# A change to a kernel

A Trainium2 kernel in Tile for eight cores. Each change is traced through the code before it is run; then its result is given, and at the end why.

## The kernel

This version passes the check below.

~~~python
import math
import concourse.bass as bass
import concourse.tile as tile
from concourse import mybir
F32 = mybir.dt.float32
BF16 = mybir.dt.bfloat16
F16 = mybir.dt.float16
U32 = mybir.dt.uint32
ALU = mybir.AluOpType
ACT = mybir.ActivationFunctionType
AX = mybir.AxisListType
LNEXP = "natural_log_exp_and_others"
SILU = "silu_and_others"
def input_shard_spec():
    return {"L0_attn_x": (("core_a", "core_b", "hbm"), None, None)}
def kernel(tc, ins, outs):
    nc = tc.nc
    V, S, G, T, SP = nc.vector, nc.scalar, nc.gpsimd, nc.tensor, nc.sync
    with (
        tc.tile_pool(name="sb", bufs=1) as sb,
        tc.tile_pool(name="hp", bufs=4) as hp,
        tc.tile_pool(name="wk", bufs=2) as wk,
        tc.tile_pool(name="ps", bufs=1, space=bass.MemoryType.PSUM) as ps,
        tc.manual_schedule(engines={mybir.EngineType.Activation, mybir.EngineType.SP}),
    ):
        def st(shape, dt, name):
            return sb.tile(shape, dt, name=name)
        def big():
            return ps.tile([128, 4, 256], F32, name="psA", tag="A", bufs=2)
        def mid(shape=(128, 2, 256), dt=F32):
            return ps.tile(list(shape), dt, name="psB", tag="B", bufs=2)
        def row(n):
            return ins[n].rearrange("(o i) -> o i", o=1)
        xb = st([128, 2, 128], BF16, "xb")
        SP.dma_start(out=xb[:], in_=ins["L0_attn_x"][0].rearrange("(p j) d -> p j d", j=2))
        S.preload_act_table_set(LNEXP)
        w1raw = st([128, 9, 512], BF16, "w1raw")
        w2 = st([128, 9, 512], BF16, "w2")
        wr1 = st([128, 32], BF16, "wr1")
        def load_w1(a, b):
            SP.dma_start(out=w1raw[:, a:b, :], in_=ins["L0_ffn_We1"][a:b].rearrange("e d i -> d e i"))
        def load_w2(a, b):
            SP.dma_start(out=w2[:, a:b, :], in_=ins["L0_ffn_We2"][a:b].rearrange("e (p c) n -> p e (c n)", c=4))
        load_w1(0, 1)
        SP.dma_start(out=wr1[:], in_=ins["L0_ffn_Wr1"][:, :])
        load_w1(1, 3)
        load_w2(0, 2)
        load_w1(3, 5)
        load_w2(2, 4)
        load_w1(5, 7)
        load_w2(4, 6)
        load_w1(7, 8)
        SP.dma_start(out=w1raw[:, 8, :], in_=ins["L0_ffn_Ws1"][:, :])
        load_w2(6, 8)
        SP.dma_start(out=w2[:, 8, :], in_=ins["L0_ffn_Ws2"].rearrange("(p c) n -> p (c n)", c=4))
        vecs = st([8, 128], BF16, "vecs")
        w_in = st([128, 256], BF16, "w_in")
        SP.dma_start(out=w_in[:], in_=ins["L0_attn_W_in"][:, :])
        cwb = st([128, 3, 128], BF16, "cwb")
        SP.dma_start(out=cwb[:], in_=ins["L0_attn_conv_w"].rearrange("k o d -> (o k) d").partition_broadcast(128))
        for i, n in enumerate(("L0_attn_gamma", "L0_attn_beta", "L0_attn_conv_b", "L0_attn_b_dt", "L0_attn_A",
                               "L0_attn_D_skip", "L1_ffn_mu_r", "L1_ffn_mu_k")):
            SP.dma_start(out=vecs[i:i + 1, :], in_=row(n))
        wcat = st([128, 112], BF16, "wcat")
        SP.dma_start(out=wcat[:, 0:64], in_=ins["L0_attn_W_xp"][:, :])
        SP.dma_start(out=wcat[:, 64:80], in_=ins["L0_attn_W_Bg"][:, :])
        SP.dma_start(out=wcat[:, 96:112], in_=ins["L0_attn_W_Cg"][:, :])
        wup = st([112, 128], BF16, "wup")
        SP.dma_start(out=wup[0:64, :], in_=ins["L0_attn_W_dt"][:, :])
        SP.dma_start(out=wup[64:80, :], in_=ins["L0_attn_W_Bp"][:, :])
        SP.dma_start(out=wup[96:112, :], in_=ins["L0_attn_W_Cp"][:, :])
        w_out = st([128, 128], BF16, "w_out")
        SP.dma_start(out=w_out[:], in_=ins["L0_attn_W_out"][:, :])
        lw = st([128, 5, 128], BF16, "lw")
        for i, n in enumerate(("L1_ffn_W_r", "L1_ffn_W_k", "L1_ffn_W_v", "L1_attn_Wv", "L1_attn_Wo")):
            SP.dma_start(out=lw[:, i, :], in_=ins[n][:, :])
        spl = st([64, 128], BF16, "spl")
        SP.dma_start(out=spl[:], in_=ins["L1_attn_splat_positions"][:, :])
        vec2 = st([2, 64], BF16, "vec2")
        SP.dma_start(out=vec2[0:1, :], in_=row("L1_attn_splat_log_scales"))
        SP.dma_start(out=vec2[1:2, :], in_=row("L1_attn_splat_amplitudes"))
        idf = st([128, 128], F32, "idf")
        G.memset(idf[:], 0.0)
        G.affine_select(out=idf[:], in_=idf[:], compare_op=ALU.not_equal, fill=1.0, base=0,
                        pattern=[[-1, 128]], channel_multiplier=1)
        idh = st([128, 128], F16, "idh")
        V.tensor_copy(idh[:], idf[:])
        trk = st([128, 128], BF16, "trk")
        V.tensor_scalar(trk[:], idf[:], idf[:, 127:128], None, ALU.subtract)
        idb = st([128, 128], BF16, "idb")
        V.tensor_copy(idb[:], idf[:])
        xnT_F = [st([128, 256], F16, f"xnTF{i}") for i in range(2)]
        rh = [st([33, 256], F32, f"rh{i}") for i in range(2)]
        G.memset(xnT_F[0][:], 1.0)
        G.memset(rh[0][:], 1.0)
        NB = 2
        b1c = st([128, NB, 4], F32, "b1c")
        G.dma_start(out=b1c[:], in_=ins["L0_ffn_be1"][0:NB].rearrange("e (p c) -> p e c", c=4))
        br1 = st([32, 1], F32, "br1")
        G.dma_start(out=br1[:], in_=ins["L0_ffn_br1"].rearrange("(i o) -> i o", o=1))
        wr2 = st([33, 8], F32, "wr2")
        G.dma_start(out=wr2[0:32, :], in_=ins["L0_ffn_Wr2"][:, :])
        G.dma_start(out=wr2[32:33, :], in_=row("L0_ffn_br2"))
        w1 = st([128, 9, 512], F16, "w1")
        G.dma_start(out=w1[127:128, 0:8, :], in_=ins["L0_ffn_be1"].rearrange("(o e) i -> o e i", o=1))
        G.dma_start(out=w1[127:128, 8, :], in_=row("L0_ffn_bs1"))
        b2 = st([9, 128], F16, "b2")
        G.dma_start(out=b2[0:8, :], in_=ins["L0_ffn_be2"][:, :])
        G.dma_start(out=b2[8:9, :], in_=row("L0_ffn_bs2"))
        iota8 = st([128, 8], F32, "iota8")
        for e in range(8):
            G.memset(iota8[:, e:e + 1], float(e))
        ec = st([128, 2, 8], F32, "ec")
        G.memset(ec[:], math.e)
        ech = st([128, 2], F32, "ech")
        G.memset(ech[:], math.exp(0.5))
        b2d = st([9, 128], F16, "b2d")
        G.tensor_scalar(b2d[:], b2[:], 2.0, 0.0, ALU.mult, ALU.add)
        G.memset(xnT_F[1][:], 1.0)
        G.memset(rh[1][:], 1.0)
        ones = st([128, 128], F32, "ones")
        G.memset(ones[:], 1.0)
        onesh = st([128, 64], F16, "onesh")
        G.memset(onesh[:], 1.0)
        def stats(x, name):
            mv = st([128, 2, 2], F32, name + "mv")
            for j in range(2):
                bs = wk.tile([128, 6], F32, name="bs", tag="bs")
                V.bn_stats(bs[:], x[:, j, :])
                V.bn_aggr(mv[:, j, :], bs[:])
            return mv
        eps1 = st([128, 2], F32, "eps1")
        V.memset(eps1[:, 0:1], 1e-5)
        V.memset(eps1[:, 1:2], 1e-10)
        def rstd_of(mv, name, a=1.0, which=0):
            r = st([128, 2], F32, name + "rs")
            S.activation(r[:], mv[:, :, 1], ACT.Ln, bias=eps1[:, which:which + 1], scale=a)
            S.activation(r[:], r[:], ACT.Exp, scale=-0.5)
            return r
        def normalize(x, mv, r, dt, name):
            xn = st([128, 2, 128], dt, name + "xn")
            for j in range(2):
                V.tensor_scalar(xn[:, j, :], x[:, j, :], mv[:, j, 0:1], r[:, j:j + 1], ALU.subtract, ALU.mult)
            return xn
        def transpose2(xn, dt):
            ident = idh if dt == F16 else idf
            p = mid((128, 2, 128), dt)
            for j in range(2):
                T.transpose(p[:, j, :], xn[:, j, :], ident[:])
            return p
        def tview(ap):
            return ap.rearrange("q (p j) -> q j p", j=2)
        def derive_w1(e):
            p = mid((128, 512))
            T.matmul(p[:], trk[:], w1raw[:, e, :], start=True, stop=True)
            V.tensor_copy(w1[0:127, e, :], p[0:127, :])
        def moe(x, idx, first):
            nm = f"F{idx}"
            mv = stats(x, nm)
            r = rstd_of(mv, nm)
            S.preload_act_table_set(SILU)
            xn = normalize(x, mv, r, F16, nm)
            p = transpose2(xn, F16)
            pf = p[:].rearrange("q j t -> q (j t)")
            xnT = xnT_F[idx]
            xnP = st([128, 256], F16, nm + "xnP")
            V.tensor_copy(xnP[:], pf)
            V.tensor_copy(xnT[0:127, :], pf[0:127])
            pr = mid((32, 256))
            T.matmul(pr[:], wr1[:], xnP[:], start=True, stop=True)
            V.tensor_scalar(rh[idx][0:32, :], pr[:], br1[:], 0.0, ALU.add, ALU.max)
            pl = mid((128, 2, 8))
            for j in range(2):
                T.matmul(pl[:, j, :], rh[idx][:, j * 128:(j + 1) * 128], wr2[:], start=True, stop=True)
            lg = st([128, 2, 8], F32, nm + "lg")
            V.tensor_copy(lg[:], pl[:])
            m8 = st([128, 2, 8], F32, nm + "m8")
            i8 = st([128, 2, 8], U32, nm + "i8")
            for j in range(2):
                V.max(m8[:, j, :], lg[:, j, :])
            dd = st([128, 2, 8], F32, nm + "dd")
            V.tensor_tensor(dd[:], m8[:], m8[:, :, 0:1].broadcast_to([128, 2, 8]), ALU.subtract)
            ex = st([128, 2, 8], F32, nm + "ex")
            G.tensor_tensor(ex[:], ec[:], dd[:], ALU.pow)
            for j in range(2):
                V.max_index(i8[:, j, :], m8[:, j, :], lg[:, j, :])
            i8f = st([128, 2, 2], F32, nm + "i8f")
            V.tensor_copy(i8f[:], i8[:, :, 0:2])
            sm = st([128, 2], F32, nm + "sm")
            V.reduce_sum(sm[:], ex[:], axis=AX.X)
            V.reciprocal(sm[:], sm[:])
            q = st([128, 2], F32, nm + "q")
            V.scalar_tensor_tensor(q[:], ex[:, :, 1], 1.0, sm[:], ALU.subtract, ALU.mult)
            G.tensor_tensor(q[:], ech[:], q[:], ALU.pow)
            wsel = st([128, 2, 2], F32, nm + "wsel")
            V.tensor_scalar(wsel[:, 0, :], q[:], 1.0, 2.0, ALU.add, ALU.mult)
            V.reciprocal(wsel[:, 0, :], wsel[:, 0, :])
            V.tensor_scalar(wsel[:, 1, :], wsel[:, 0, :], -1.0, 0.5, ALU.mult, ALU.add)
            wg = st([128, 2, 9], F32, nm + "wg")
            wg2 = st([128, 2, 8], F32, nm + "wg2")
            G.memset(wg[:, :, 8:9], 0.5)
            for j in range(2):
                G.tensor_scalar(wg[:, j, 0:8], iota8[:], i8f[:, j, 0:1], wsel[:, 0, j:j + 1], ALU.is_equal, ALU.mult)
                G.tensor_scalar(wg2[:, j, :], iota8[:], i8f[:, j, 1:2], wsel[:, 1, j:j + 1], ALU.is_equal, ALU.mult)
            G.tensor_tensor(wg[:, :, 0:8], wg[:, :, 0:8], wg2[:], ALU.add)
            acc = st([128, 2, 128], F32, nm + "acc")
            wgT = st([9, 2, 128], F16, nm + "wgT")
            for e in range(9):
                cols = first and e < NB
                if first and not cols:
                    derive_w1(e)
                pa = big()
                for c in range(4):
                    lw_ = (w1raw if cols else w1)[:, e, :].rearrange("q (p c) -> q c p", c=4)[:, c, :]
                    T.matmul(pa[:, c, :], lw_, (xnP if cols else xnT)[:], start=True, stop=True)
                h = hp.tile([128, 4, 256], F16, name="h", tag="h")
                if cols:
                    for c in range(4):
                        S.activation(h[:, c, :], pa[:, c, :], ACT.Silu, bias=b1c[:, e, c:c + 1])
                else:
                    S.activation(h[:], pa[:], ACT.Silu)
                py = ps.tile([128, 2, 128], F32, name="psY", tag="Y", bufs=2)
                if e == 8:
                    pw = mid((9, 2, 128))
                    for j in range(2):
                        T.transpose(pw[:, j, :], wg[:, j, :], idf[:])
                    V.tensor_copy(wgT[:], pw[:])
                for j in range(2):
                    if e == 8:
                        T.matmul(py[:, j, :], wgT[:, j, :], b2d[:], start=True, stop=False)
                    for c in range(4):
                        T.matmul(py[:, j, :], h[:, c, j * 128:(j + 1) * 128], w2[:, e, c * 128:(c + 1) * 128],
                                 start=(c == 0 and e < 8), stop=(c == 3))
                for j in range(2):
                    V.scalar_tensor_tensor(acc[:, j, :], py[:, j, :], 0.5 if e == 8 else wg[:, j, e:e + 1],
                                           (x if e == 0 else acc)[:, j, :], ALU.mult, ALU.add)
            S.preload_act_table_set(LNEXP)
            return acc
        x1 = moe(xb, 0, True)
        pv = mid((128, 16), BF16)
        T.transpose(pv[:, 0:8], vecs[0:8, :], idb[0:8, 0:8])
        vt = st([128, 8], F32, "vt")
        V.tensor_copy(vt[:], pv[:, 0:8])
        gamma, beta, convb, bdt, Acol, Dcol, mur, muk = [vt[:, i:i + 1] for i in range(8)]
        winf = st([128, 128], F32, "winf")
        G.tensor_copy(winf[:], w_in[:, 128:256])
        wconv = st([128, 3, 128], F32, "wconv")
        for k in range(3):
            G.tensor_tensor(wconv[:, k, :], w_in[:, 0:128], cwb[:, k, :], ALU.mult)
        woutf = st([128, 128], F32, "woutf")
        G.tensor_copy(woutf[:], w_out[:])
        pc = mid((112, 128), BF16)
        T.transpose(pc[0:80, :], wcat[:, 0:80], idb[:])
        T.transpose(pc[96:112, :], wcat[:, 96:112], idb[:])
        wcatT = st([112, 128], BF16, "wcatT")
        V.tensor_copy(wcatT[0:80, :], pc[0:80, :])
        V.tensor_copy(wcatT[96:112, :], pc[96:112, :])
        wdbc = st([128, 3, 128], F32, "wdbc")
        for i, (a, b) in enumerate(((0, 64), (64, 80), (96, 112))):
            pm = mid((128, 128))
            T.matmul(pm[:], wcatT[a:b, :], wup[a:b, :], start=True, stop=True)
            V.tensor_copy(wdbc[:, i, :], pm[:])
        xT = st([128, 258], F32, "AxT")
        G.memset(xT[:, 0:1], 0.0)
        G.memset(xT[:, 257:258], 0.0)
        mv = stats(x1, "A")
        r2 = rstd_of(mv, "A2", 1.0 + 1e-5, 1)
        r = rstd_of(mv, "A")
        S.preload_act_table_set(SILU)
        xn = normalize(x1, mv, r2, F32, "A")
        p = transpose2(xn, F32)
        V.tensor_scalar(tview(xT[:, 1:257]), p[:], gamma, beta, ALU.mult, ALU.add)
        px = mid((128, 256))
        for k in range(3):
            T.matmul(px[:], wconv[:, k, :], xT[:, k:k + 256], start=(k == 0), stop=(k == 2))
        pz = mid((128, 256))
        T.matmul(pz[:], winf[:], xT[:, 1:257], start=True, stop=True)
        xa = st([128, 256], F32, "xa")
        S.activation(xa[:], px[:], ACT.Silu, bias=convb)
        sz = st([128, 256], F32, "sz")
        S.activation(sz[:], pz[:], ACT.Silu)
        S.preload_act_table_set(LNEXP)
        pd = big()
        for i in range(3):
            T.matmul(pd[:, i, :], wdbc[:, i, :], xa[:], start=True, stop=True)
        ab = st([128, 256], F32, "ab")
        V.tensor_scalar(ab[:], pd[:, 0, :], bdt, 40.0, ALU.add, ALU.min)
        S.activation(ab[:], ab[:], ACT.Exp)
        S.activation(ab[:], ab[:], ACT.Ln, bias=1.0)
        dl = st([128, 256], F32, "dl")
        V.scalar_tensor_tensor(dl[:], pd[:, 0, :], bdt, ab[:], ALU.add, ALU.max)
        dA = st([128, 256], F32, "dA")
        S.activation(dA[:], dl[:], ACT.Exp, scale=Acol)
        u = st([128, 256], F32, "u")
        V.tensor_tensor(u[:], pd[:, 1, :], xa[:], ALU.mult)
        V.tensor_tensor(u[:], u[:], dl[:], ALU.mult)
        hs = st([128, 256], F32, "hs")
        V.tensor_tensor_scan(hs[:], dA[:], u[:], 0.0, ALU.mult, ALU.add)
        cs = st([128, 256], F32, "cs")
        V.tensor_tensor(cs[:], pd[:, 2, :], sz[:], ALU.mult)
        xd = st([128, 256], F32, "xd")
        V.scalar_tensor_tensor(xd[:], xa[:], Dcol, sz[:], ALU.mult, ALU.mult)
        base = st([128, 2, 128], F32, "Abase")
        for j in range(2):
            V.tensor_scalar(base[:, j, :], x1[:, j, :], mv[:, j, 0:1], r[:, j:j + 1], ALU.subtract, ALU.mult)
        G.tensor_tensor(base[:], base[:], x1[:], ALU.add)
        V.tensor_tensor(hs[:], hs[:], cs[:], ALU.mult)
        po = mid((128, 2, 128))
        for j in range(2):
            T.matmul(po[:, j, :], tview(xd[:])[:, j, :], woutf[:], start=True, stop=False)
            T.matmul(po[:, j, :], tview(hs[:])[:, j, :], woutf[:], start=False, stop=True)
        x2 = st([128, 2, 128], F32, "x2")
        V.tensor_tensor(x2[:], base[:], po[:], ALU.add)
        for e in range(NB):
            derive_w1(e)
        x3 = moe(x2, 1, False)
        mu1 = st([128, 2], F32, "mu1")
        V.tensor_scalar(mu1[:], vt[:, 6:8], -1.0, 1.0, ALU.mult, ALU.add)
        pv2 = mid((64, 2), BF16)
        T.transpose(pv2[:], vec2[:], idb[0:2, 0:2])
        la = st([64, 2], F32, "la")
        V.tensor_copy(la[:], pv2[:])
        lwT = st([128, 4, 128], BF16, "lwT")
        for i in range(4):
            pt = mid((128, 128), BF16)
            T.transpose(pt[:], lw[:, i, :], idb[:])
            V.tensor_copy(lwT[:, i, :], pt[:])
        wr_f = st([128, 2, 128], F32, "wr_f")
        G.tensor_scalar(wr_f[:, 0, :], lwT[:, 0, :], mur, None, ALU.mult)
        G.tensor_scalar(wr_f[:, 1, :], lwT[:, 0, :], mu1[:, 0:1], None, ALU.mult)
        wr_h = st([128, 2, 128], F16, "wr_h")
        G.tensor_copy(wr_h[:], wr_f[:])
        wk_h = st([128, 2, 128], F16, "wk_h")
        G.tensor_scalar(wk_h[:, 0, :], lwT[:, 1, :], muk, None, ALU.mult)
        G.tensor_scalar(wk_h[:, 1, :], lwT[:, 1, :], mu1[:, 1:2], None, ALU.mult)
        wv_q = st([128, 128], BF16, "wv_q")
        G.tensor_scalar(wv_q[:], lwT[:, 2, :], 0.25, None, ALU.mult)
        pm = mid((128, 128))
        T.matmul(pm[:], lwT[:, 3, :], lw[:, 4, :], start=True, stop=True)
        wvo = st([128, 128], F16, "wvo")
        V.tensor_copy(wvo[:], pm[:])
        pp = mid((128, 64), BF16)
        T.transpose(pp[:], spl[:], idb[0:64, 0:64])
        pm2 = st([128, 64], F16, "pm2")
        V.tensor_scalar(pm2[:], pp[:], -2.0, None, ALU.mult)
        pT = st([128, 64], F32, "pT")
        V.tensor_copy(pT[:], pp[:])
        pT2 = st([128, 64], F32, "pT2")
        G.tensor_tensor(pT2[:], pT[:], pT[:], ALU.mult)
        spf = st([64, 128], F32, "spf")
        p2c = st([64, 1], F32, "p2c")
        G.tensor_tensor(spf[:], spl[:], spl[:], ALU.mult)
        V.reduce_sum(p2c[:], spf[:], axis=AX.X)
        a2 = st([64, 1], F32, "a2")
        V.tensor_tensor(a2[:], la[:, 1:2], la[:, 1:2], ALU.mult)
        qc = st([64, 1], F32, "qc")
        S.activation(qc[:], la[:, 0:1], ACT.Exp, scale=-2.0)
        V.tensor_scalar(qc[:], qc[:], -0.5, None, ALU.mult)
        pq = mid((128, 64))
        qd = st([64, 64], F32, "qd")
        V.tensor_scalar(qd[:], idf[0:64, 0:64], qc[:], None, ALU.mult)
        T.matmul(pq[:], ones[0:64, :], qd[:], start=True, stop=True)
        qb = st([128, 64], F32, "qb")
        V.tensor_copy(qb[:], pq[:])
        def cmix(x, nm, fine, out_dt):
            mv = stats(x, nm)
            r = rstd_of(mv, nm)
            S.preload_act_table_set(SILU)
            dt = F32 if fine else F16
            xn = normalize(x, mv, r, dt, nm)
            p = transpose2(xn, dt)
            xh = st([128, 257], F16, nm + "xh")
            G.memset(xh[:, 0:1], 0.0)
            V.tensor_copy(tview(xh[:, 1:257]), p[:])
            if fine:
                xt = st([128, 257], F32, nm + "xt")
                G.memset(xt[:, 0:1], 0.0)
                S.copy(tview(xt[:, 1:257]), p[:])
                wr = wr_f
            else:
                xt, wr = xh, wr_h
            pk = mid((128, 256))
            T.matmul(pk[:], wk_h[:, 0, :], xh[:, 1:257], start=True, stop=False)
            T.matmul(pk[:], wk_h[:, 1, :], xh[:, 0:256], start=False, stop=True)
            pr = mid((128, 2, 128))
            for j in range(2):
                T.matmul(pr[:, j, :], tview(xt[:, 1:257])[:, j, :], wr[:, 0, :], start=True, stop=False)
                T.matmul(pr[:, j, :], tview(xt[:, 0:256])[:, j, :], wr[:, 1, :], start=False, stop=True)
            rk = st([128, 256], F32, nm + "rk")
            S.activation(rk[:], pk[:], ACT.Relu)
            ka = st([128, 256], F16, nm + "ka")
            V.tensor_tensor(ka[:], pk[:], rk[:], ALU.mult)
            pv = mid((128, 2, 128))
            for j in range(2):
                T.matmul(pv[:, j, :], tview(ka[:])[:, j, :], wv_q[:], start=True, stop=True)
            th = st([128, 2, 128], F32, nm + "th")
            S.activation(th[:], pr[:], ACT.Tanh, scale=0.5)
            V.scalar_tensor_tensor(th[:], th[:], 1.0, pv[:], ALU.add, ALU.mult)
            y = st([128, 2, 128], out_dt, nm + "y")
            V.tensor_tensor(y[:], th[:], x[:], ALU.add)
            return y
        x4 = cmix(x3, "K", True, F32)
        S.preload_act_table_set(LNEXP)
        mv = stats(x4, "Gs")
        r = rstd_of(mv, "Gs")
        xn = normalize(x4, mv, r, F16, "Gs")
        p = transpose2(xn, F16)
        pf = p[:].rearrange("q j t -> q (j t)")
        xh = st([128, 256], F16, "Gxh")
        V.tensor_copy(xh[:], pf)
        xq = st([128, 256], F16, "Gxq")
        S.activation(xq[:], pf, ACT.Square)
        pg = mid((128, 2, 64))
        for j in range(2):
            T.matmul(pg[:, j, :], xh[:, j * 128:(j + 1) * 128], pm2[:], start=True, stop=False)
            T.matmul(pg[:, j, :], xq[:, j * 128:(j + 1) * 128], onesh[:], start=False, stop=False)
            T.matmul(pg[:, j, :], ones[:], pT2[:], start=False, stop=True)
        pgT = mid((64, 256))
        T.matmul(pgT[:], pm2[:], xh[:], start=True, stop=False)
        T.matmul(pgT[:], onesh[:], xq[:], start=False, stop=True)
        pvv = ps.tile([128, 2, 128], F32, name="psY", tag="Y", bufs=2)
        for j in range(2):
            T.matmul(pvv[:, j, :], xh[:, j * 128:(j + 1) * 128], wvo[:], start=True, stop=True)
        v1 = st([128, 2, 129], BF16, "v1")
        G.memset(v1[:, :, 128:129], 1.0)
        S.copy(v1[:, :, 0:128], pvv[:])
        ga = st([128, 2, 64], F32, "ga")
        for j in range(2):
            V.scalar_tensor_tensor(ga[:, j, :], pg[:, j, :], 0.0, qb[:], ALU.max, ALU.mult)
        ge = st([128, 2, 64], BF16, "ge")
        S.activation(ge[:], ga[:], ACT.Exp)
        gaT = st([64, 256], F32, "gaT")
        V.tensor_scalar(gaT[:], pgT[:], p2c[:], 0.0, ALU.add, ALU.max)
        geT = st([64, 256], BF16, "geT")
        S.activation(geT[:], gaT[:], ACT.Exp, scale=qc[:])
        pM = mid((64, 129))
        for j in range(2):
            T.matmul(pM[:], ge[:, j, :], v1[:, j, :], start=(j == 0), stop=(j == 1))
        Mb = st([64, 129], BF16, "Mb")
        V.tensor_scalar(Mb[:], pM[:], a2[:], None, ALU.mult)
        pO = mid((128, 2, 129))
        for j in range(2):
            T.matmul(pO[:, j, :], geT[:, j * 128:(j + 1) * 128], Mb[:], start=True, stop=True)
        rd = st([128, 2], F32, "rd")
        V.tensor_scalar(rd[:], pO[:, :, 128], 1e-8, None, ALU.add)
        V.reciprocal(rd[:], rd[:])
        x5 = st([128, 2, 128], F32, "x5")
        for j in range(2):
            V.scalar_tensor_tensor(x5[:, j, :], pO[:, j, 0:128], rd[:, j:j + 1], x4[:, j, :], ALU.mult, ALU.add)
        y = cmix(x5, "L", False, BF16)
        every = st([128, 8, 256], BF16, "every")
        with tc.collective(replica_groups=[list(range(8))], shared_outs=[every[:]], sems=1) as cc:
            (recv,) = cc.sems
            cc.remote_dma_broadcast_einops(every[:], y[:].rearrange("p j d -> p (j d)"), remote_sem=recv,
                                           repeat="R p f -> S p R f")
            cc.wait_inc(recv, 16, acquire=[every[:]])
        SP.dma_start(out=outs[0].rearrange("r (p j) d -> p r (j d)", j=2), in_=every[:])
~~~

## The check

Each version is built for the chip and then run in the instruction-level simulator with its race detector on. The run must end, and the outputs must be finite and agree with the reference within bounds. A version can fail by a data race, a semaphore race, a deadlock, NaN or inf, wrong values, a read of memory that it has not written, or a refusal by the build. The simulator fills memory that was never written with NaN and refuses most reads of bytes that still belong to an earlier tile. Tile gives a tile its slot at its first write; tiles of one tag take their slots in the order in which the code first writes them, while other ready work may be reordered; a deadlock over slots is found when the kernel is built.

## Change 1, to the kernel above

~~~diff
--- before.py
+++ after.py
@@ -41,9 +41,17 @@
             SP.dma_start(out=w1raw[:, a:b, :], in_=ins["L0_ffn_We1"][a:b].rearrange("e d i -> d e i"))
         def load_w2(a, b):
             SP.dma_start(out=w2[:, a:b, :], in_=ins["L0_ffn_We2"][a:b].rearrange("e (p c) n -> p e (c n)", c=4))
+        NB = 2
+        b1r = st([128, NB, 4], BF16, "b1r")
+        br1 = st([32, 1], BF16, "br1")
+        wr2r = st([33, 8], BF16, "wr2r")
         load_w1(0, 1)
         SP.dma_start(out=wr1[:], in_=ins["L0_ffn_Wr1"][:, :])
+        SP.dma_start(out=b1r[:], in_=ins["L0_ffn_be1"][0:NB].rearrange("e (p c) -> p e c", c=4))
+        SP.dma_start(out=br1[:], in_=ins["L0_ffn_br1"].rearrange("(i o) -> i o", o=1))
         load_w1(1, 3)
+        SP.dma_start(out=wr2r[0:32, :], in_=ins["L0_ffn_Wr2"][:, :])
+        SP.dma_start(out=wr2r[32:33, :], in_=row("L0_ffn_br2"))
         load_w2(0, 2)
         load_w1(3, 5)
         load_w2(2, 4)
@@ -79,6 +87,13 @@
         vec2 = st([2, 64], BF16, "vec2")
         SP.dma_start(out=vec2[0:1, :], in_=row("L1_attn_splat_log_scales"))
         SP.dma_start(out=vec2[1:2, :], in_=row("L1_attn_splat_amplitudes"))
+        wz = st([128, 512], BF16, "wz")
+        V.memset(wz[:], 0.0)
+        def warm(n):
+            p = mid((128, 512))
+            for _ in range(n):
+                T.matmul(p[:], wz[:, 0:128], wz[:], start=True, stop=True)
+        warm(11)
         idf = st([128, 128], F32, "idf")
         G.memset(idf[:], 0.0)
         G.affine_select(out=idf[:], in_=idf[:], compare_op=ALU.not_equal, fill=1.0, base=0,
@@ -93,35 +108,25 @@
         rh = [st([33, 256], F32, f"rh{i}") for i in range(2)]
         G.memset(xnT_F[0][:], 1.0)
         G.memset(rh[0][:], 1.0)
-        NB = 2
-        b1c = st([128, NB, 4], F32, "b1c")
-        G.dma_start(out=b1c[:], in_=ins["L0_ffn_be1"][0:NB].rearrange("e (p c) -> p e c", c=4))
-        br1 = st([32, 1], F32, "br1")
-        G.dma_start(out=br1[:], in_=ins["L0_ffn_br1"].rearrange("(i o) -> i o", o=1))
-        wr2 = st([33, 8], F32, "wr2")
-        G.dma_start(out=wr2[0:32, :], in_=ins["L0_ffn_Wr2"][:, :])
-        G.dma_start(out=wr2[32:33, :], in_=row("L0_ffn_br2"))
         w1 = st([128, 9, 512], F16, "w1")
         G.dma_start(out=w1[127:128, 0:8, :], in_=ins["L0_ffn_be1"].rearrange("(o e) i -> o e i", o=1))
         G.dma_start(out=w1[127:128, 8, :], in_=row("L0_ffn_bs1"))
         b2 = st([9, 128], F16, "b2")
         G.dma_start(out=b2[0:8, :], in_=ins["L0_ffn_be2"][:, :])
         G.dma_start(out=b2[8:9, :], in_=row("L0_ffn_bs2"))
-        iota8 = st([128, 8], F32, "iota8")
+        iota = st([128, 2, 8], F32, "iota")
         for e in range(8):
-            G.memset(iota8[:, e:e + 1], float(e))
-        ec = st([128, 2, 8], F32, "ec")
-        G.memset(ec[:], math.e)
-        ech = st([128, 2], F32, "ech")
-        G.memset(ech[:], math.exp(0.5))
-        b2d = st([9, 128], F16, "b2d")
-        G.tensor_scalar(b2d[:], b2[:], 2.0, 0.0, ALU.mult, ALU.add)
+            G.memset(iota[:, :, e:e + 1], float(e))
         G.memset(xnT_F[1][:], 1.0)
         G.memset(rh[1][:], 1.0)
         ones = st([128, 128], F32, "ones")
         G.memset(ones[:], 1.0)
         onesh = st([128, 64], F16, "onesh")
         G.memset(onesh[:], 1.0)
+        b2d = st([9, 128], F16, "b2d")
+        G.tensor_scalar(b2d[:], b2[:], 2.0, 0.0, ALU.mult, ALU.add)
+        b1c = st([128, NB, 4], F32, "b1c")
+        wr2 = st([33, 8], F32, "wr2")
         def stats(x, name):
             mv = st([128, 2, 2], F32, name + "mv")
             for j in range(2):
@@ -168,6 +173,9 @@
             V.tensor_copy(xnT[0:127, :], pf[0:127])
             pr = mid((32, 256))
             T.matmul(pr[:], wr1[:], xnP[:], start=True, stop=True)
+            if first:
+                V.tensor_copy(wr2[:], wr2r[:])
+                V.tensor_copy(b1c[:], b1r[:])
             V.tensor_scalar(rh[idx][0:32, :], pr[:], br1[:], 0.0, ALU.add, ALU.max)
             pl = mid((128, 2, 8))
             for j in range(2):
@@ -181,31 +189,41 @@
             dd = st([128, 2, 8], F32, nm + "dd")
             V.tensor_tensor(dd[:], m8[:], m8[:, :, 0:1].broadcast_to([128, 2, 8]), ALU.subtract)
             ex = st([128, 2, 8], F32, nm + "ex")
-            G.tensor_tensor(ex[:], ec[:], dd[:], ALU.pow)
-            for j in range(2):
-                V.max_index(i8[:, j, :], m8[:, j, :], lg[:, j, :])
-            i8f = st([128, 2, 2], F32, nm + "i8f")
-            V.tensor_copy(i8f[:], i8[:, :, 0:2])
+            dn = st([128, 2, 8], F32, nm + "dn")
             sm = st([128, 2], F32, nm + "sm")
-            V.reduce_sum(sm[:], ex[:], axis=AX.X)
-            V.reciprocal(sm[:], sm[:])
             q = st([128, 2], F32, nm + "q")
-            V.scalar_tensor_tensor(q[:], ex[:, :, 1], 1.0, sm[:], ALU.subtract, ALU.mult)
-            G.tensor_tensor(q[:], ech[:], q[:], ALU.pow)
-            wsel = st([128, 2, 2], F32, nm + "wsel")
-            V.tensor_scalar(wsel[:, 0, :], q[:], 1.0, 2.0, ALU.add, ALU.mult)
-            V.reciprocal(wsel[:, 0, :], wsel[:, 0, :])
-            V.tensor_scalar(wsel[:, 1, :], wsel[:, 0, :], -1.0, 0.5, ALU.mult, ALU.add)
+            sel = st([128, 2, 2, 8], F32, nm + "sel")
+            sel2 = st([128, 2, 2, 8], F32, nm + "sel2")
             wg = st([128, 2, 9], F32, nm + "wg")
-            wg2 = st([128, 2, 8], F32, nm + "wg2")
             G.memset(wg[:, :, 8:9], 0.5)
-            for j in range(2):
-                G.tensor_scalar(wg[:, j, 0:8], iota8[:], i8f[:, j, 0:1], wsel[:, 0, j:j + 1], ALU.is_equal, ALU.mult)
-                G.tensor_scalar(wg2[:, j, :], iota8[:], i8f[:, j, 1:2], wsel[:, 1, j:j + 1], ALU.is_equal, ALU.mult)
-            G.tensor_tensor(wg[:, :, 0:8], wg[:, :, 0:8], wg2[:], ALU.add)
+            def gates_exp():
+                S.activation(ex[:], dd[:], ACT.Tanh, scale=0.5)
+                V.tensor_scalar(dn[:], ex[:], -1.0, 1.0, ALU.mult, ALU.add)
+                V.reciprocal(dn[:], dn[:])
+                V.scalar_tensor_tensor(ex[:], ex[:], 1.0, dn[:], ALU.add, ALU.mult)
+                V.reduce_sum(sm[:], ex[:], axis=AX.X)
+                V.reciprocal(sm[:], sm[:])
+                V.scalar_tensor_tensor(q[:], ex[:, :, 1], 1.0, sm[:], ALU.subtract, ALU.mult)
+            def gates_select():
+                for j in range(2):
+                    V.max_index(i8[:, j, :], m8[:, j, :], lg[:, j, :])
+                i8f = st([128, 2, 2], F32, nm + "i8f")
+                V.tensor_copy(i8f[:], i8[:, :, 0:2])
+                for k in range(2):
+                    V.tensor_tensor(sel[:, k, :, :], iota[:], i8f[:, :, k:k + 1].broadcast_to([128, 2, 8]),
+                                    ALU.is_equal)
+                V.tensor_tensor(sel2[:, 0, :, :], sel[:, 0, :, :], sel[:, 1, :, :], ALU.add)
+                V.tensor_tensor(sel2[:, 1, :, :], sel[:, 0, :, :], sel[:, 1, :, :], ALU.subtract)
+                V.tensor_scalar(sel2[:], sel2[:], 0.25, None, ALU.mult)
+            def gates_final():
+                S.activation(q[:], q[:], ACT.Tanh, scale=-0.25)
+                for j in range(2):
+                    V.scalar_tensor_tensor(wg[:, j, 0:8], sel2[:, 1, j, :], q[:, j:j + 1], sel2[:, 0, j, :],
+                                           ALU.mult, ALU.add)
             acc = st([128, 2, 128], F32, nm + "acc")
             wgT = st([9, 2, 128], F16, nm + "wgT")
-            for e in range(9):
+            hh = {}
+            def layer1(e):
                 cols = first and e < NB
                 if first and not cols:
                     derive_w1(e)
@@ -213,12 +231,14 @@
                 for c in range(4):
                     lw_ = (w1raw if cols else w1)[:, e, :].rearrange("q (p c) -> q c p", c=4)[:, c, :]
                     T.matmul(pa[:, c, :], lw_, (xnP if cols else xnT)[:], start=True, stop=True)
-                h = hp.tile([128, 4, 256], F16, name="h", tag="h")
+                h = hh[e] = hp.tile([128, 4, 256], F16, name="h", tag="h")
                 if cols:
                     for c in range(4):
                         S.activation(h[:, c, :], pa[:, c, :], ACT.Silu, bias=b1c[:, e, c:c + 1])
                 else:
                     S.activation(h[:], pa[:], ACT.Silu)
+            def layer2(e):
+                h = hh[e]
                 py = ps.tile([128, 2, 128], F32, name="psY", tag="Y", bufs=2)
                 if e == 8:
                     pw = mid((9, 2, 128))
@@ -234,6 +254,16 @@
                 for j in range(2):
                     V.scalar_tensor_tensor(acc[:, j, :], py[:, j, :], 0.5 if e == 8 else wg[:, j, e:e + 1],
                                            (x if e == 0 else acc)[:, j, :], ALU.mult, ALU.add)
+            for e in range(11):
+                if e < 9:
+                    layer1(e)
+                if e == 1:
+                    gates_exp()
+                    gates_select()
+                if e == 2:
+                    gates_final()
+                if e >= 2:
+                    layer2(e - 2)
             S.preload_act_table_set(LNEXP)
             return acc
         x1 = moe(xb, 0, True)
~~~

### Trace

1. The hunks, in order.
   - Loads: `NB` moves up. New `b1r` [128,2,4], `br1` [32,1] and `wr2r` [33,8], all BF16, are loaded on SP.
   - Warm-up: `wz` [128,512] BF16 and `warm(11)`, which puts 11 matmuls into one tag B tile.
   - Constants: the GpSimd casting loads of `b1c`, `br1`, `wr2` go, as do `iota8`, `ec`, `ech`. `iota` [128,2,8] arrives; `b2d` moves later; `b1c` and `wr2` become F32 tiles without a load.
   - `moe` head: two vector copies under `if first`.
   - Gates: GpSimd `pow` is replaced by `ACT.Tanh`, and the selection by `sel`, `sel2`.
   - Expert loop: split into `layer1`, `layer2`, with layer 2 two trips late; tags A, B, Y, h.

2. Can SP load these inputs into BF16? The Trainium skill says a casting DMA belongs to the GpSimd queue, so the sources must be BF16 already. `We1`, `Wr1`, `gamma` and others go from SP into BF16 tiles in the passing kernel, and the single setup makes BF16 for `be1`, `br1`, `Wr2`, `br2` the likely reading, though the input dtypes are not printed. Shapes: `b1r` takes 2 experts × 4 values per partition, matching `e (p c) -> p e c`. `wr2r` rows 0..31 and row 32 are both written, so all 33 partitions are filled.

3. Who writes `wr2` and `b1c` before their first read? `V.tensor_copy(wr2[:], wr2r[:])` and `V.tensor_copy(b1c[:], b1r[:])` come ahead of `pl` and of the first Silu in code order, and Tile tracks both dependencies. In the second call `wr2` keeps its contents, while `b1c` is unread because `cols` is false. Both are covered.

4. `br1` is now a BF16 pointer scalar in `V.tensor_scalar(rh[idx][0:32, :], pr[:], br1[:], 0.0, ...)`. Might that be illegal? The Trainium skill's Vector engine page has [P,1] operands read at their own dtype and converted on load; only two pointer scalars must agree, and here the second is an immediate. The ScalarE bias and the matmul operand remain F32 through the copies.

5. Warm-up: `wz` is fully zeroed by `V.memset`. `p` is 128 × 512 F32, exactly 2 KiB, one bank. All 11 matmuls use `start=True` on one engine, whose writes land in issue order. Nobody reads `p`, so its release depends only on those matmuls, and the next tag B tile can take the slot. PSUM stays at A 2×2 banks, B 2, Y 2: 8 in all.

6. Gate shapes. `iota[:, :, e:e+1]` is [128,2,1], filled for e = 0..7. `i8f[:, :, k:k+1]` is [128,2,1] broadcast to [128,2,8], the form that `m8` already uses. `sel[:, k, :, :]` is [128,2,8]; both k are written, so `sel2` planes 0 and 1 read written data. `sel2[:, 1, j, :]` and `wg[:, j, 0:8]` are [128,8]; `q[:, j:j+1]` is an F32 [128,1] scalar. Vector inputs all start at partition 0, in one quadrant.

7. Gate values. With t = tanh(d/2), exp(d) = (1+t)/(1−t). `dn` = 1−t, and d ≤ 0 puts it in [1,2], so no reciprocal of zero occurs. `ex` = (t+1)·dn is the old exponential; at d = 0 it is 1. Cancellation near t = −1 costs only a small absolute error. Next q = (ex1−1)/sum, that is p2−p1. Formerly the first weight was 1/(2(1+exp(q/2))) = 0.5·sigmoid(−q/2) = 0.25(1+tanh(−q/4)). Now `scale=-0.25` gives that tanh, and `wg` = 0.25(s0−s1)·T + 0.25(s0+s1): 0.25(1+T) for the first choice and 0.25(1−T) for the second. The old second weight, 0.5 minus the first, is the same. Values agree.

8. Tanh table: could a wrong set be active? `S.preload_act_table_set(SILU)` precedes the loop, and `cmix` already runs `ACT.Tanh` under that same set. LNEXP is loaded only after the loop.

9. Loop by hand. e=0: layer1(0). e=1: layer1(1), then `gates_exp` and `gates_select`. e=2: layer1(2), `gates_final`, layer2(0). A middle trip, e=5: layer1(5), layer2(3). e=9 and e=10: only layer2(7), layer2(8). All nine experts run in order, so `acc` starts from `x` at e=0 and ends with the shared expert. `wg[:, j, 0:8]` is written before layer2(0); column 8 comes from the memset, so the transposes at layer2(8) read full tiles.

10. h slots: four. h4, in layer1(4), reuses h0's slot; layer2(0) was written at e=2. h5 reuses h1's, whose reader layer2(1) sits at e=3. h8 needs h4's, read at e=6. At most three are live at the write of a new h: h(e), h(e−1), h(e−2). `hh[e]` picks the right tile.

11. Does the manual order on ScalarE close a cycle? Its order is Silu 0, Silu 1, Tanh on `dd`, Silu 2, Tanh on `q`, Silu 3. Tanh on `dd` needs only the logits. Silu 2 needs pa2, whose tag A slot is freed by Silu 0, and w1[2] from `derive_w1(2)`, which needs a B slot freed by vector copies of `pr` or `pl`. Tanh on `q` needs vector work after the first Tanh. py2 waits for py0's accumulation, which needs `wg`, hence the Tanh on `q`, ahead of Silu 3. No edge points backwards.

12. Tag B order in the first call: warm, transpose, pr, pl, derive 2..8, pw. Derive 8 is written at e=8, pw at e=10; each has its vector reader. Y alternates two slots with readers in `layer2`. Removed GpSimd loads take only their own waits with them. SBUF growth is around 1.5 KiB, with the big weights near 27 KiB in total, far from the limit.

13. Weighing: nothing followed to a fault. The riskiest new access is the BF16 `br1` scalar, together with SP loads whose source dtype is inferred; the engine's own-dtype scalar rule closes the first, and the other SP-to-BF16 loads support the second. The ScalarE order with four h slots closes by count. The forecast is that this version passes.

Verdict before the run: it passes the check (chance of passing: 87 in 100).

### Result

The version passed the check.

## Why change 1 passed

A near version read memory that it had not written, or went out of bounds:

~~~text
concourse.bass_interp.WorkerFailure: Worker process crashed during simulation: 1 (exit code 1), 2 (exit code 1), 3 (exit code 1), 4 (exit code 1), 5 (exit code 1), 6 (exit code 1), 7 (exit code 1), 8 (exit code 1)
Worker 1 raised RuntimeError: Attempt to read data for sbuf tensor F0wg_268 (id: 56) accessed memory that's uninitialized
(The other workers' errors are in this exception's `raised`, and on stderr.)
~~~

From that version to this one:

~~~diff
--- before.py
+++ after.py
@@ -223,5 +223,6 @@
             acc = st([128, 2, 128], F32, nm + "acc")
             wgT = st([9, 2, 128], F16, nm + "wgT")
-            for e in range(9):
+            hh = {}
+            def layer1(e):
                 cols = first and e < NB
                 if first and not cols:
@@ -231,5 +232,5 @@
                     lw_ = (w1raw if cols else w1)[:, e, :].rearrange("q (p c) -> q c p", c=4)[:, c, :]
                     T.matmul(pa[:, c, :], lw_, (xnP if cols else xnT)[:], start=True, stop=True)
-                h = hp.tile([128, 4, 256], F16, name="h", tag="h")
+                h = hh[e] = hp.tile([128, 4, 256], F16, name="h", tag="h")
                 if cols:
                     for c in range(4):
@@ -237,9 +238,6 @@
                 else:
                     S.activation(h[:], pa[:], ACT.Silu)
-                if e == 1:
-                    gates_exp()
-                    gates_select()
-                if e == 2:
-                    gates_final()
+            def layer2(e):
+                h = hh[e]
                 py = ps.tile([128, 2, 128], F32, name="psY", tag="Y", bufs=2)
                 if e == 8:
@@ -257,4 +255,14 @@
                     V.scalar_tensor_tensor(acc[:, j, :], py[:, j, :], 0.5 if e == 8 else wg[:, j, e:e + 1],
                                            (x if e == 0 else acc)[:, j, :], ALU.mult, ALU.add)
+            for e in range(11):
+                if e < 9:
+                    layer1(e)
+                if e == 1:
+                    gates_exp()
+                    gates_select()
+                if e == 2:
+                    gates_final()
+                if e >= 2:
+                    layer2(e - 2)
             S.preload_act_table_set(LNEXP)
             return acc
~~~

The easiest place to break is the order between `gates_final()` and the first layer 2. Only `G.memset(wg[:, :, 8:9], 0.5)` fills any of `wg` early; columns 0 to 7 are written by `gates_final()`, now called in trip e=2. The first consumer is the accumulation with `wg[:, j, e:e + 1]`.

In this version `if e >= 2: layer2(e - 2)` stands after `gates_final()` in the same trip, so column 0 is read only after its write in traced order, and Tile orders the two.

The near version had the gate calls in the same places, but each trip ran its own layer 2 straight after. Trip 0 therefore read `wg[:, j, 0:1]`, and trip 1 column 1, before `gates_final()` had been traced. A read with no earlier writer gets no dependency, and the simulator refused it: `F0wg_268 ... accessed memory that's uninitialized`. The message names the tensor, not the instruction; the trip 0 read is the likely one. The rule comes from the stated check, a read of memory not written, and from the code's order. The original kernel was protected because it computed all of `wg` before `for e in range(9):`.

The delay also needs three `h` tiles alive at a new write, within `bufs=4`.

The trace in hindsight. Step 9 decided it: "`wg[:, j, 0:8]` is written before layer2(0)". Step 10's slot count holds on recount: h(e), h(e−1), h(e−2), and h8 reuses h4's slot after layer2(4) in trip 6.

Step 8, "LNEXP is loaded only after the loop": it is also preloaded at the head of the kernel; what holds is that no LNEXP preload lies between the SILU preload and the loop's end.

Step 11, "freed by vector copies of `pr` or `pl`": `pr` is read by `V.tensor_scalar(rh[idx][0:32, :], pr[:], br1[:], ...)`; only `pl` is copied.

Step 2 rested on unprinted input dtypes; the pass settles that the builder takes those SP loads. It also settles the BF16 `br1` scalar for this check and the absence of a slot deadlock. The chip was not run.

To carry over. When a computation is moved into a software-pipelined loop, find the trip and position of its first write and of its first consumer, and check that the write is traced earlier for every column read. Then count the tiles kept alive by the delay against the pool's slots.
